# A change to a kernel

A Trainium2 kernel in raw Bass. Each change is traced through the code before it is run; then its result is given, and at the end why.

## The inputs

From the reference program:

~~~python
kernel_name = 'mk_xattn_ffn_d1_seqx_r8_828e6c'
~~~

The reference program's inputs, by name, type and shape:

~~~text
x: float32 [64, 128, 128]
ctx_768: float32 [64, 77, 96]
L0_xattn_q_w: float32 [128, 128]
L0_xattn_q_b: float32 [128]
L0_xattn_kv_w: float32 [96, 256]
L0_xattn_kv_b: float32 [256]
L0_xattn_proj_w: float32 [128, 128]
L0_xattn_proj_b: float32 [128]
L0_ffn_gamma: float32 [128]
L0_ffn_beta: float32 [128]
L0_ffn_router_w: float32 [8, 128]
L0_ffn_W1: float32 [8, 128, 512]
L0_ffn_W2: float32 [8, 512, 128]
~~~

## The kernel

This version passes the check below. Parts that the changes do not touch are left out, as marked.

~~~python
from contextlib import ExitStack
import concourse.bass as bass
from concourse import mybir
F = mybir.dt.float32
R = mybir.dt.float32r
U32 = mybir.dt.uint32
ALU = mybir.AluOpType
ACT = mybir.ActivationFunctionType
AX = mybir.AxisListType
NB, S, D = 64, 128, 128
CS, CD = 77, 96
H, HD = 16, 8
E, FF = 8, 512
# ... lines 14 to 20 stand in the diff
TC = 4 * S
KC = 4 * CS
SCALE = float(HD) ** -0.5
EPS = 1e-5
TEMP = 1.5
N_LDW, N_LDV, N_CV = 6 * 16, 13 * 16, 15
SLOTS = "SC0 Pv2 ST0 ON SC1 Pv3 ST1 MT SC2 ST2 PR Pu0 OT SC3 ST3 Pu1"
class Sems:
    def __init__(self, nc, ctx):
        self.nc, self.ctx, self.made = nc, ctx, {}
    def __getitem__(self, name):
        if name not in self.made:
            self.made[name] = self.ctx.enter_context(self.nc.semaphore("s_" + name))
        return self.made[name]
class Waiter:
    def __init__(self, eng, sems):
        self.eng, self.sems, self.met = eng, sems, {}
    def wait_ge(self, name, value):
        if value > self.met.get(name, 0):
            self.met[name] = value
            self.eng.wait_ge(self.sems[name], value)
def stage_order():
    at = lambda c, *names: [(n, c) for n in names] if 0 <= c < NC else []
    gap = lambda n: [None] * n
    def front(c0, i):
        c, n = c0 + 1, c0 + 2
        if i == 0:
            return at(c, "CT", "CH", "CL", "XT", "XP")
        if i == 1:
            return at(c, "KP", "QP", "KH") + at(n, "LX") + at(c, "KL", "QH", "QL") + [None]
        if i == 2:
            two = [("KG", c, 0), ("KG", c, 1), ("KG", c, 2), ("KG", c, 3), ("QG", c, 0), ("QG", c, 1)]
            return (two if 0 <= c < NC else []) + at(n, "A0", "A1", "A2") + (at(n, "WP") if n == 0 else [])
        two = [("QG", c, 2), ("QG", c, 3)]
        return (two if 0 <= c < NC else []) + at(c, "VP") + at(n, "XH")
    def norms(c):
        return (at(c, "B0", "B1", "B2") + gap(5) + at(c, "B3") + gap(9) + at(c, "C0", "C1", "C2") + gap(5) + at(c, "C3")
                + at(c, "XR") + gap(12) + at(c, "XS", "ZT") + gap(4) + at(c, "ZH", "ZL"))
    def router(c):
        return (at(c, "RT") + gap(6) + at(c, "LT") + gap(1) + at(c, "LS") + gap(2) + at(c, "LE") + gap(3)
                + [("TP", c, k) for k in range(13)] + gap(1) + at(c, "RK") + gap(2) + [("TP", c, k) for k in range(13, 17)])
# ... lines 62 to 68 stand in the diff
    def counted(c):
# ... lines 70 to 81 stand in the diff
        for steps in tails:
            put(steps.pop(0) if steps else None)
    ok = lambda b: 0 <= b < NB
    for t in range(-8, NB + 4):
        c0, i = divmod(t, 4)
        if i == 1 and 0 <= c0 - 2 < NC:
            tails[0] += norms(c0 - 2)
        if i == 1 and 0 <= c0 - 3 < NC:
            tails[1] += router(c0 - 3)
        if t >= 4 and t % 6 == 4 and t // 6 < E:
            put(("WL", t // 6))
        if t >= 5 and t % 6 in (5, 0) and (t - 5) // 6 < E:
            put(("WS", (t - 5) // 6, 0 if t % 6 == 5 else 1))
        near = front(c0, i)
        steps = []
        if t % 2 == 1 and ok(t + 1):
            put(("KD", (t + 1) // 2))
        if t % 2 == 0 and ok(t):
            steps.append(("QD", t // 2))
        of = {"SC": ("SC", t), "ST": ("ST", t - 2), "Pv": ("PV", t - 3), "Pu": ("PV", t - 2), "ON": ("ON", t - 4),
              "MT": ("MT", t - 1), "PR": ("PR", t - 4), "OT": ("OT", t - 3)}
        for s in SLOTS.split():
            name, b = of[s[:2]]
            if ok(b):
                steps.append((name, b, int(s[2:])) if s[2:] else (name, b))
        n = max(len(steps), 1)
        fed = 0
        for k in range(n):
            if k < len(steps):
                put(steps[k])
            while near and fed < len(near) * (k + 1) // n:
                put(near[fed])
                fed += 1
            go()
        for step in near[fed:]:
            put(step)
# ... lines 118 to 128 stand in the diff
def bank_uses(order):
    uses, taken, n, late = {}, [0, 0, 0], 0, False
    for step in order:
        late = late or step[0] == "BT"
        if step[0] in BANKED:
            k = 2 if late else n % 3
            uses[step] = (k, taken[k])
            taken[k] += 1
# ... lines 137 to 152 stand in the diff
            out.append(("BT", u + 1))
        k2 = k - LAG
        if 0 <= k2 < 4 * NBLK:
            u2, f2 = divmod(k2, 4)
# ... lines 157 to 178 stand in the diff
        sems = Sems(nc, st)
        def tile(ctx, name, shape, dt=F, n=1):
            ts = [ctx.enter_context(nc.sbuf_tensor(f"{name}_{i}" if n > 1 else name, shape, dt)) for i in range(n)]
            return ts[0] if n == 1 else ts
        xs = nc.dram_tensor("xs", (E * AREA + (E - 1) * BLK, ROW), F, kind="Internal").ap()
        wsd = nc.dram_tensor("wsd", (E, 4, 128, 512), F, kind="Internal").ap()
        ys = nc.dram_tensor("ys", (2 * NB * S + (2 * E - 1) * BLK, D), F, kind="Internal").ap()
        res = nc.dram_tensor("res", (NB, S, D), F, kind="Internal").ap()
        xn = tile(st, "xn", [128, TC], F, 2)
        tri = tile(st, "tri", [128, 128])
        ones = tile(st, "ones", [128, 128])
        tri24 = tile(st, "tri24", [128, 24, 24])
        places = tile(st, "places", [128, 9])
        p512, eoff = places[:, 0:1], places[:, 1:9]
        eo2 = tile(st, "eo2", [128, 25])
        tokf = tile(st, "tokf", [128, 4], F, 2)
        dst = tile(st, "dst", [128, 4, 8])
        ws = tile(st, "ws", [128, 4, 512], R)
        idf = tile(st, "idf", [128, 128])
        selr = tile(st, "selr", [128, 16, 128], R)
        rwh, rwl = tile(st, "rw", [128, 128], R, 2)
# ... lines 200 to 203 left out
        xTh, xTl = tile(st, "xTs", [128, TC], R, 2)
# ... lines 205 to 213 left out
        zh, zl = tile(st, "zs", [128, TC], R, 2)
# ... lines 215 to 244 left out
        tab = tile(st, "tab", [128, NBLK, 10])
        padi = tile(st, "padi", [128, 8], U32)
        offi = tile(st, "offi", [128, NBLK], U32)
        ebi = tile(st, "ebi", [128, NBLK], U32)
# ... lines 249 to 251 left out
        qwh, qwl = tile(sa, "qws", [128, 128], R, 2)
        kwh, kwl = tile(sa, "kws", [CD, 128], R, 2)
# ... lines 254 to 260 left out
        ch, cl = tile(sa, "cs", [CD, KC], R, 2)
        qf = tile(sa, "qf", [128, TC])
        qh, ql = tile(sa, "qs", [128, TC], R, 2)
        kf = tile(sa, "kf", [128, KC])
        kh, kl = tile(sa, "ks", [128, KC], R, 2)
        qc = tile(sa, "qc", [128, 4, 4, S], R, 2)
        kc = tile(sa, "kc", [128, 4, 4, CS], R, 2)
        qd = tile(sa, "qd", [128, 2, 4, 4, S], R, 2)
        kd = tile(sa, "kd", [128, 2, 4, 4, CS], R, 2)
        v9 = tile(sa, "v9", [CS, 4 * H, 9], F, 2)
        P = tile(sa, "P", [CS, 4 * S], F, 4)
        mx = tile(sa, "mx", [128, 16], F, 2)
        nm = tile(sa, "nm", [16, 128], R, 2)
        osb = tile(sa, "osb", [128, 4, 128], F, 2)
        rd = tile(sa, "rd", [128, 16], F, 2)
        on = tile(sa, "on", [128, 128], F, 2)
        wr = tile(sa, "wr", [128, 2, 512], F, 2)
        oT = tile(sa, "oT", [128, 128], F, 2)
        sa.close()
        sb = ExitStack()
        xb = [xb0] + tile(sb, "xb", [128, 4, ROW], F, 2)
        cum = cum1, tile(sb, "cum2", [128, 24, 24])
        xnb = tile(sb, "xnb", [128, TC], F, 2)
        gh, gl = tile(sb, "gh", [128, TC], R, 2), tile(sb, "gl", [128, TC], R, 2)
# ... lines 285 to 292 stand in the diff
        w4 = tile(sb, "w4", [128, 4, 2], F, NYO + 4)
        to = tile(sb, "to", [128, 4], U32, NYO + 4)
        rr = tile(sb, "rr", [128, NC, TC])
        y0, y1 = tile(sb, "y0", [128, TC], F, 4), tile(sb, "y1", [128, TC], F, 4)
        sb.close()
# ... lines 298 to 307 stand in the diff
        hid = ps + pT
        W2v = W2.rearrange("e (k p) d -> e p k d", p=128)
        lines = lambda a, c: a[TC * c:TC * (c + 1), :].rearrange("(p q) d -> p (q d)", p=128)
        rows_out = out.rearrange("b n d -> (b n) d")
        rows_res = res.rearrange("b n d -> (b n) d")
        def bank(*step):
            s, n = uses[step]
            return pm[s], f"pm{s}", n
        def freed(*step):
            s, n = uses[step]
            return f"pm{s}", n + 1
        qc_done = lambda c, g: freed("QG", c, g)
        kc_done = lambda c, g: freed("KG", c, g)
        block = st.enter_context(nc.Block())
        @block.sync
        def _(eng):
            w = Waiter(eng, sems)
            def load(dst, src, name):
                eng.dma_start(dst, src).then_inc(sems[name], 16)
            def x_load(c):
                load(xin[c % 4][:, :, :], x[4 * c:4 * c + 4].rearrange("b n d -> n b d"), f"lx{c % 4}")
            def c_load(c):
                load(cin[c % 3][:, :, :], ctx_in[4 * c:4 * c + 4].rearrange("b m d -> m b d"), f"lc{c % 3}")
            def LX(c):
# ... lines 332 to 339 left out
            def sel_load(g):
                w.wait_ge("c_sel", g - 1)
                load(stg[g % 2][:, :, :], sel[:, 4 * g - 8:4 * g - 4, :], f"ld_sel{g % 2}")
            def XT(c):
# ... lines 344 to 346 left out
            def KD(p):
# ... lines 348 to 351 left out
                if p >= 2:
                    w.wait_ge("S", 8 * (p - 1))
                for j in range(4):
                    load(kd[s][32 * j:32 * j + 32, :, :, j, :].rearrange("p i g m -> p (i g) m").bitcast(F),
                         kc[c % 2][32 * j:32 * j + 32, i:i + 2, :, :].rearrange("p i g m -> p (i g) m").bitcast(F), f"kd{s}")
            def QD(p):
# ... lines 358 to 363 left out
                for j in range(4):
                    load(qd[s][32 * j:32 * j + 32, :, :, j, :].rearrange("p i g m -> p (i g) m").bitcast(F),
                         qc[c % 2][32 * j:32 * j + 32, i:i + 2, :, :].rearrange("p i g m -> p (i g) m").bitcast(F), f"qd{s}")
            def MT(b):
                p = b // 2
                w.wait_ge(*freed("MT", b))
                w.wait_ge(f"qd{p % 2}", 64 * (p // 2 + 1))
                load(qd[p % 2][24:25, b % 2, :, :, :].rearrange("p g j n -> p (g j) n").bitcast(F), nm[b % 2][:, :].bitcast(F),
                     f"nm{b % 2}")
            def XS(c):
                w.wait_ge("xr", 4 * c + 4)
                load(res[4 * c:4 * c + 4].rearrange("b n d -> n b d"), xr[c % 2][:, :, :], f"sx{c % 2}")
            def WL(e_):
                s = e_ % 2
                w.wait_ge("wlo", 2 * (e_ - 1))
                load(wr[s][:, 0, :], W1[e_], f"wr{s}")
                load(wr[s][:, 1, :].rearrange("p (k d) -> p k d", k=4), W2v[e_], f"wr{s}")
            def WS(e_, k):
                if k:
                    w.wait_ge("wlo", 2 * e_ + 2)
                    load(wsd[e_].rearrange("a p w -> p a w"), ws[:, :, :].bitcast(F), "wst")
            def many(src, lo, hi, top):
                return list(nc.values_load_multi_w_load_instructions(src[0:1, lo:hi], engines=[mybir.EngineType.SP], min_val=0,
                                                                     max_val=top)[1])
            def PD():
                w.wait_ge("padi", 1)
                for at in many(padi, 0, E, E * AREA - BLK):
                    load(xs[bass.ds(at, BLK), :].rearrange("(p q) w -> p (q w)", p=128),
                         spare[0:BLK, :].rearrange("(p q) w -> p (q w)", p=128), "pads")
            at_row, at_exp = {}, {}
            def BX(u):
                if u not in at_row:
                    w.wait_ge("tab", 1 if u < K1 else 2)
                    top = min(u + 4, K1 if u < K1 else NBLK)
                    at_row.update(zip(range(u, top), many(offi, u, top, E * AREA + (E - 2) * BLK)))
                    at_exp.update(zip(range(u, top), many(ebi, u, top, E - 1)))
                    for s in range(2):
                        w.wait_ge(f"sw{s}", 128 * ((NC - 2 - s) // 2 if u < K1 else NC // 2))
                    if u >= K1:
                        w.wait_ge("pads", 16 * (E + 1))
                if u == 1:
                    w.wait_ge(*freed("PR", NB - 1))
                w.wait_ge("bT", u - 2)
                w.wait_ge("w8", u - 2)
                load(flat(xb[u % 3]), xs[bass.ds(at_row[u], BLK), :].rearrange("(p q) w -> p (q w)", p=128), f"xb{u % 3}")
# ... lines 409 to 429 stand in the diff
                load(y1[k][:, :], lines(ys[NB * S:2 * NB * S], c), f"cb{k}")
            x_load(0)
            load(idf[:, :], ident, "ld_id")
            c_load(0)
            for dst, src in ((wst[:, 0, :], qw), (wst[0:CD, 1, :], kw), (wst[:, 2, 0:8], rwT), (cols[:, 0:1], qb),
                             (cols[:, 1:2], kb), (cols[:, 4:5], one24)):
                load(dst, src, "ld_w")
            for g in range(2):
                load(stg[g][:, :, :], sel[:, 8 + 4 * g:12 + 4 * g, :], f"ld_sel{g}")
            for dst, src in ((vwf[:, :], vw), (pwf[:, :], pw), (vbb[:, :], vb), (pbb[:, :], pb), (cols[:, 2:3], gam),
                             (cols[:, 3:4], bet), (iot[:, :, :], iota), (tri[:, :], cst[:, 0:128]),
                             (flat(tri24), cst[:, 128:704]), (places[:, :], cst[:, 704:713]),
                             (eo2[:, :], cst[:, 713:738]), (pair[0][:, 1, :], cst[:, 738:754]), (pair[1][:, 1, :], cst[:, 738:763])):
                load(dst, src, "ld_v")
# ... lines 444 to 450 stand in the diff
            for k in range(4):
                w.wait_ge(f"so{k}", 16 * (NC // 4))
        @block.tensor
        def _(eng):
            w = Waiter(eng, sems)
            def three(dst, wh, wl, xh_, xl, name):
                eng.matmul(dst, wl, xh_, start=True, stop=False)
                eng.matmul(dst, wh, xh_, start=False, stop=False)
                eng.matmul(dst, wh, xl, start=False, stop=True).then_inc(sems[name], 1)
            def XT(c):
                w.wait_ge("ld_id", 16)
                w.wait_ge("xh", 4 * c + 4)
                t, s, n = bank("XT", c)
                w.wait_ge(s, n)
                for i in range(4):
                    ins = eng.transpose(t[:, i * 128:(i + 1) * 128], xh[c % 2][:, i, :], idf[:, :])
                ins.then_inc(sems["xT"], 1)
            def QP(c):
                w.wait_ge("c_lo", 3)
                w.wait_ge(*freed("XT", c))
                t, s, n = bank("QP", c)
                w.wait_ge(s, n)
                three(t[:, :], qwh[:, :], qwl[:, :], xTh[:, :], xTl[:, :], "q")
# ... lines 474 to 481 left out
            def KP(c):
# ... lines 483 to 485 left out
                three(t[:, 0:KC], kwh[:, :], kwl[:, :], ch[:, :], cl[:, :], "k")
# ... lines 487 to 509 left out
            def SC(b, g):
# ... lines 511 to 514 left out
                eng.matmul(ps[k % 2][:, 0:KC], qc[c % 2][:, i, g, :], kd[p % 2][:, b % 2, g, :, :], start=True,
                           stop=True).then_inc(sems["S"], 1)
            def MT(b):
                w.wait_ge("mx", 4 * b + 4)
                t, s, n = bank("MT", b)
# ... lines 520 to 527 left out
            def PV(b, g):
# ... lines 529 to 534 left out
                for j in range(4):
                    ins = eng.matmul(po[32 * j:32 * j + 9, g * 128:(g + 1) * 128], v9[c % 2][:, i * H + 4 * g + j, :],
                                     P[k % 4][:, j * S:(j + 1) * S], start=True, stop=True)
# ... lines 538 to 562 left out
            def RT(c):
                w.wait_ge("zl", c + 1)
                t, s, n = bank("RT", c)
                w.wait_ge(s, n)
                three(t[:, :], rwh[:, :], rwl[:, :], zh[:, :], zl[:, :], "rt")
            def LT(c):
                w.wait_ge(*freed("RT", c))
# ... lines 570 to 581 left out
                ins = eng.matmul(t[:, 0:8], ones[:, :], tsum[c % 2][:, :], start=False, stop=True)
                if c in COUNTED:
                    w.wait_ge("tsum", c + 2)
                    ins = eng.matmul(t[:, 8:16], ones[:, :], tsum[(c + 1) % 2][:, :], start=True, stop=True)
                ins.then_inc(sems["rk"], 1)
            def TM(k):
                w.wait_ge("ta", 13 if k == 1 else 31)
                t, s, n = bank("TM", k)
                w.wait_ge(s, n)
                m = 10 * (K1 if k == 1 else NBLK - K1)
                eng.matmul(t[:, 0:m], ones[:, :], flat(diag)[:, 0:m], start=True, stop=True).then_inc(sems["tm"], 1)
            def BT(u):
                w.wait_ge(f"xb{u % 3}", 16 * (u // 3 + 1))
                w.wait_ge("pm1", before[1])
                w.wait_ge("xnb", u)
                w.wait_ge("yo", min(u - 2, K1))
                for q in range(4):
                    ins = eng.transpose(pm[1][:, q * 128:(q + 1) * 128], xb[u % 3][:, q, 0:128], idf[:, :])
# ... lines 600 to 613 stand in the diff
                    w.wait_ge("osb", NB)
                if f == 0:
# ... lines 616 to 624 stand in the diff
                    w.wait_ge("xnb", u + 3)
                else:
                    w.wait_ge("pm2", taken_a[2])
                    w.wait_ge("yo", u)
                for q in range(4):
                    ins = eng.transpose(pm[1 if u < K1 else 2][:, q * 128:(q + 1) * 128], yT[u % 2][:, q * 128:(q + 1) * 128], idf[:, :])
                ins.then_inc(sems["yX"], 1)
            w.wait_ge("c_v", N_CV)
            stages = {"XT": XT, "QP": QP, "CT": CT, "KP": KP, "QG": QG, "KG": KG, "VP": VP, "SC": SC, "MT": MT, "ST": ST, "PV": PV,
                      "OT": OT, "ON": ON, "PR": PR, "ZT": ZT, "RT": RT, "LT": LT, "RK": RK, "TM": TM, "BT": BT, "M1": M1, "M2": M2,
                      "YT": YT}
            for name, *at in order:
                if name in stages:
                    stages[name](*at)
        @block.scalar
        def _(eng):
            w = Waiter(eng, sems)
            def sel_copy(g):
                w.wait_ge(f"ld_sel{g % 2}", 16 * (g // 2 + 1))
                eng.copy(selr[:, (4 * g + 8) % 16:(4 * g + 8) % 16 + 4, :], stg[g % 2][:, :, :]).then_inc(sems["c_sel"], 1)
            def XT(c):
                t, s, _ = bank("XT", c)
                w.wait_ge("xT", c + 1)
                w.wait_ge("q", c)
                eng.copy(xTh[:, :], t[:, :]).then_inc(sems["xTh"], 1)
# ... lines 650 to 652 left out
            def QP(c):
                t, s, _ = bank("QP", c)
# ... lines 655 to 658 left out
            def CT(c):
                t, s, _ = bank("CT", c)
# ... lines 661 to 663 left out
                eng.copy(cf[c % 2][:, :], t[0:CD, 0:KC]).then_inc(sems[s], 1)
            def KP(c):
                t, s, _ = bank("KP", c)
# ... lines 667 to 672 left out
            def QG(c, g):
                if g % 2 == 0:
                    return
                t, s, _ = bank("QG", c, g)
                w.wait_ge("qc", 4 * c + g + 1)
                if c >= 2:
                    w.wait_ge("S", 16 * (c - 1))
                    for p in (2 * c - 4, 2 * c - 3):
                        w.wait_ge(f"qd{p % 2}", 64 * (p // 2 + 1))
                eng.copy(qc[c % 2][:, :, g, :], t[:, :].rearrange("p (i n) -> p i n", i=4)).then_inc(sems[s], 1)
            def KG(c, g):
                t, s, _ = bank("KG", c, g)
# ... lines 685 to 691 left out
            def MT(b):
                t, s, _ = bank("MT", b)
# ... lines 694 to 696 left out
                eng.copy(nm[b % 2][:, :], t[0:16, 0:128]).then_inc(sems[s], 1)
# ... lines 698 to 702 left out
            def PV(b, g):
# ... lines 704 to 708 left out
                eng.copy(osb[b % 2][:, :, :], po[:, :]).then_inc(sems["osb"], 1)
            def ON(b):
                t, s, _ = bank("ON", b)
                w.wait_ge("onT", b + 1)
                w.wait_ge("pr", b - 1)
                eng.copy(oT[b % 2][:, :], t[:, 0:128]).then_inc(sems[s], 1)
            def ZT(c):
                t, s, _ = bank("ZT", c)
# ... lines 717 to 721 left out
            def RT(c):
                t, s, _ = bank("RT", c)
                w.wait_ge("rt", c + 1)
                w.wait_ge("lT", c)
                eng.copy(lg[:, :], t[0:8, :]).then_inc(sems[s], 1)
            def LE(c):
                w.wait_ge(*freed("LT", c))
                eng.activation(sm[c % 2][:, 1, :, :], sm[c % 2][:, 0, :, :], ACT.Exp, scale=1.0 / TEMP).then_inc(sems["r2"], 1)
            def WS(e_, k):
                s = e_ % 2
                w.wait_ge(f"wr{s}", 32 * (e_ // 2 + 1))
                w.wait_ge("wst", 16 * e_)
                eng.copy(ws[:, 2 * k, :], wr[s][:, k, :]).then_inc(sems["whi"], 1)
            def BT(u):
                w.wait_ge(*freed("PR", NB - 1))
                w.wait_ge("bT", u + 1)
                w.wait_ge("gl", u - 1)
                eng.activation(xnb[u % 2][:, :], pm[1][:, :], ACT.Identity, bias=cols[:, 3:4], scale=cols[:, 2:3]).then_inc(sems["xnb"], 1)
            def M1(u, f):
                k = 4 * u + f
                t = hid[k % 4]
                w.wait_ge("M1", k + 1)
                w.wait_ge("sl", k - 2)
# ... lines 745 to 755 stand in the diff
        @block.vector
        def _(eng):
            w = Waiter(eng, sems)
            def stats(c, k, src, *i4):
                if c >= 1:
                    w.wait_ge(f"mv{k}", 4 * c)
                for i in i4:
                    eng.bn_stats(bst[:, k, i, :], src[:, i, :]).then_inc(sems[f"bst{k}"], 1)
            def aggr(c, k):
                w.wait_ge(f"bst{k}", 4 * c + 4)
                if c >= 2:
                    w.wait_ge(f"rs{k}", c - 1)
                    w.wait_ge(f"nm_{k}", c - 1)
                for i in range(4):
                    eng.bn_aggr(mv[c % 2][:, k, i, :], bst[:, k, i, :]).then_inc(sems[f"mv{k}"], 1)
            def A0(c):
                w.wait_ge(f"lx{c % 4}", 16 * (c // 4 + 1))
# ... lines 773 to 790 left out
            def XT(c):
                t, s, _ = bank("XT", c)
# ... lines 793 to 805 left out
            def CL(c):
                w.wait_ge("ch", c + 1)
                eng.tensor_tensor(cl[:, :], cf[c % 2][:, :], ch[:, :].bitcast(F), ALU.subtract).then_inc(sems["cl"], 1)
# ... lines 809 to 815 left out
            def QG(c, g):
                if g % 2:
                    return
                t, s, _ = bank("QG", c, g)
                w.wait_ge("qc", 4 * c + g + 1)
                if c >= 2:
                    w.wait_ge("S", 16 * (c - 1))
# ... lines 823 to 825 left out
            def VP(c):
                t, s, _ = bank("VP", c)
# ... lines 828 to 838 left out
            def SC(b, g):
                k = 4 * b + g
                w.wait_ge("S", k + 1)
# ... lines 842 to 844 left out
            def OT(b):
                t, s, _ = bank("OT", b)
# ... lines 847 to 855 left out
            def PR(b):
                c, i = b // 4, b % 4
                t, s, _ = bank("PR", b)
# ... lines 859 to 898 left out
            def TP(c, k):
# ... lines 900 to 904 left out
                elif k == 1:
                    ready(c, "r3")
                    eng.reciprocal(r[:, 2, :], r[:, 1, :]).then_inc(sems["router"], 1)
                elif k == 2:
# ... lines 909 to 911 left out
                elif k in (3, 4):
# ... lines 913 to 915 left out
                elif k in (5, 6):
# ... lines 917 to 919 left out
                elif k == 7:
                    ready(c, "r7")
                    eng.tensor_copy(if8[b][:, :, :], i8[b][:, :, :]).then_inc(sems["router"], 1)
                elif k == 8:
# ... lines 924 to 928 left out
                elif k == 9:
# ... lines 930 to 932 left out
                elif k == 10:
# ... lines 934 to 940 left out
                    eng.scalar_tensor_tensor(dst[:, :, :], oh[b][:, 1, :, :], float(NB * S),
                                             tokf[b][:, :].unsqueeze(2).to_broadcast([128, 4, 8]), ALU.mult,
                                             ALU.add).then_inc(sems["router"], 1)
                elif k == 11:
# ... lines 945 to 950 left out
                elif k == 12:
# ... lines 952 to 954 left out
                elif k == 13:
                    t, s, _ = bank("RK", c)
# ... lines 957 to 959 left out
                    if c == NC - 1:
# ... lines 961 to 963 left out
                elif k == 14:
# ... lines 965 to 967 left out
                elif k == 15:
# ... lines 969 to 974 left out
            def WS(e_, k):
                s = e_ % 2
                w.wait_ge("whi", 2 * e_ + k + 1)
                eng.tensor_tensor(ws[:, 2 * k + 1, :], wr[s][:, k, :], ws[:, 2 * k, :].bitcast(F),
                                  ALU.subtract).then_inc(sems["wlo"], 1)
            def TN(i, j):
# ... lines 981 to 985 left out
                elif j == 1:
# ... lines 987 to 992 left out
            def TA(k, j):
                x_ = k - 1
                n, m, nb = (16, 16, K1) if k == 1 else (24, 25, NBLK - K1)
                w.wait_ge("ta", 18 * x_ + j)
                step = lambda ins: ins.then_inc(sems["ta"], 1)
                if j == 0:
# ... lines 999 to 1003 left out
                    else:
                        step(eng.tensor_scalar(line[1][:, 1:2], p512[:, :], float(K1 * BLK), None, ALU.add))
                elif j == 1:
                    step(eng.tensor_tensor(segs[x_][:, :], span[x_][:, 8:8 + n], span[x_][:, 0:n], ALU.subtract))
                elif j == 2:
                    step(eng.tensor_tensor(cum[x_][:, :, :], tri24[:, 0:n, 0:n], segs[x_][:, :].unsqueeze(1).to_broadcast([128, n, n]),
                                           ALU.mult))
                elif j == 3:
                    step(eng.tensor_reduce(upto[x_][:, 1:n + 1], cum[x_][:, :, :], AX.X, ALU.add))
                elif j == 4:
                    step(eng.tensor_scalar(past[x_][:, 1:n + 1], upto[x_][:, 1:n + 1], p512[:, 0:1], None, ALU.is_le))
                elif j == 5:
# ... lines 1016 to 1018 left out
                elif j == 6:
# ... lines 1020 to 1022 left out
                elif j == 7:
                    step(eng.tensor_tensor(hot[x_][:, :], past[x_][:, 0:m], past[x_][:, 1:m + 1], ALU.subtract))
                elif j == 8:
                    step(eng.tensor_tensor(both[x_][:, :, :], pair[x_][:, :, :], hot[x_][:, :].unsqueeze(1).to_broadcast([128, 2, m]),
                                           ALU.mult))
                elif j == 9:
                    step(eng.tensor_reduce(line[x_][:, 0:2], both[x_][:, :, :], AX.X, ALU.add))
                elif j == 10:
                    step(eng.tensor_tensor(line[x_][:, 0:1], line[x_][:, 0:1], p512[:, :], ALU.add))
                elif j == 11:
                    step(eng.tensor_scalar(line[x_][:, 2:10], iot[:, 0, :], line[x_][:, 1:2], None, ALU.is_equal))
                elif j == 12:
                    step(eng.tensor_tensor(diag[:, 0:nb, :], line[x_][:, :].unsqueeze(1).to_broadcast([128, nb, 10]),
                                           idf[:, 0:nb].unsqueeze(2).to_broadcast([128, nb, 10]), ALU.mult))
                elif j == 13:
                    step(eng.tensor_scalar(left[:, 0, :], upto[0][:, 0:16], -1.0, float(K1 * BLK), ALU.mult, ALU.add))
                elif j == 14:
                    step(eng.scalar_tensor_tensor(left[:, 1, :], left[:, 0, :], 0.0, segs[0][:, :], ALU.max, ALU.min))
                elif j == 15:
                    step(eng.tensor_tensor(span[1][:, 0:8], left[:, 1, 0:8], left[:, 1, 8:16], ALU.add))
                elif j == 16:
# ... lines 1044 to 1046 left out
            def TE(k):
                t, s, _ = bank("TM", k)
                lo, hi = (0, K1) if k == 1 else (K1, NBLK)
# ... lines 1050 to 1054 left out
            def BT(u):
# ... lines 1056 to 1058 left out
                w.wait_ge(*freed("TM", 1 if u < K1 else 2))
                w.wait_ge("w4", u)
                eng.tensor_tensor(w8[:, :, :, :], xb[u % 3][:, :, 128:144].rearrange("p q (a e) -> p q a e", a=2),
                                  tab[:, u, 2:10].unsqueeze(1).unsqueeze(1).to_broadcast([128, 4, 2, 8]), ALU.mult).then_inc(sems["w8"], 1)
                w.wait_ge("xnb", u + 1)
                w.wait_ge("M1", 4 * (u - 1))
                eng.tensor_copy(gh[s][:, :], xnb[s][:, :]).then_inc(sems["gh"], 1)
                w.wait_ge("gh", u + 1)
                eng.tensor_tensor(gl[s][:, :], xnb[s][:, :], gh[s][:, :].bitcast(F), ALU.subtract).then_inc(sems["gl"], 1)
                w.wait_ge("w8", u + 1)
                if u >= NYO + 4:
                    w.wait_ge(f"ys{(u - 4) % NYO}", 64 * ((u - 4) // NYO))
                eng.tensor_reduce(w4[u % (NYO + 4)][:, :, :].rearrange("p q a -> p (q a)"), w8[:, :, :, :].rearrange("p q a e -> p (q a) e"),
                                  AX.X, ALU.add).then_inc(sems["w4"], 1)
                w.wait_ge("w4", u + 1)
                eng.tensor_copy(to[u % (NYO + 4)][:, :], w4[u % (NYO + 4)][:, :, 1]).then_inc(sems["to"], 1)
            def M1(u, f):
                k = 4 * u + f
                w.wait_ge("sf", k + 1)
                w.wait_ge("sh", k + 1)
# ... lines 1079 to 1084 stand in the diff
                eng.tensor_copy(yT[s][:, :], (pm[0], po)[s][:, :]).then_inc(sems["yT"], 1)
            def YT(u):
                s = u % 2
                w.wait_ge("yX", u + 1)
                w.wait_ge("w4", u + 1)
                if u >= NYO:
# ... lines 1091 to 1101 stand in the diff
            eng.memset(nhalf[:, :], -0.5).then_inc(sems["c_v"], 1)
            for i in range(2):
                eng.memset(v9[i][:, :, :], 1.0).then_inc(sems["c_v"], 1)
                eng.memset(osb[i][:, :, :], 0.0).then_inc(sems["c_v"], 1)
            eng.memset(ones[:, :], 1.0).then_inc(sems["c_v"], 1)
            eng.memset(msk[:, 0:2, :], 0.0).then_inc(sems["c_v"], 1)
            eng.memset(msum[:, 0:2, :], 0.0).then_inc(sems["c_v"], 1)
            eng.memset(mcum[:, 0, :], 0.0).then_inc(sems["c_v"], 1)
            for i in range(2):
                eng.memset(past[i][:, 0:1], 1.0).then_inc(sems["c_v"], 1)
                eng.memset(upto[i][:, 0:1], 0.0).then_inc(sems["c_v"], 1)
            eng.memset(past[1][:, 25:26], 0.0).then_inc(sems["c_v"], 1)
            eng.memset(span[0][:, 0:8], 0.0).then_inc(sems["c_v"], 1)
            w.wait_ge("ld_v", N_LDV)
            eng.tensor_scalar(tsum[0][:, :], eoff[:, :], 1.0 / 128, None, ALU.mult).then_inc(sems["tsum"], 1)
# ... lines 1117 to 1123 stand in the diff
        @block.gpsimd
        def _(eng):
            w = Waiter(eng, sems)
            def clear(i):
                eng.memset(kd[i][:, :, :, :, :].bitcast(F), 0.0).then_inc(sems["c_kd"], 1)
                eng.memset(qd[i][:, :, :, :, :].bitcast(F), 0.0).then_inc(sems["c_qd"], 1)
            def moments(c, k):
                b = c % 2
                w.wait_ge("c_v", N_CV)
                w.wait_ge(f"mv{k}", 4 * c + 4)
                eng.tensor_scalar(ve[b][:, k, :], mv[b][:, k, :, 1], EPS, None, ALU.add).then_inc(sems[f"ve{k}"], 1)
                eng.tensor_scalar(ng[b][:, k, :], mv[b][:, k, :, 0], -1.0, None, ALU.mult).then_inc(sems[f"nm_{k}"], 1)
                w.wait_ge(f"ve{k}", c + 1)
                eng.tensor_tensor(rs[b][:, k, :], ve[b][:, k, :], nhalf[:, :], ALU.pow).then_inc(sems[f"rs{k}"], 1)
            def apply(c, k, dst, src, name):
                b = c % 2
                w.wait_ge(f"rs{k}", c + 1)
                for i in range(4):
# ... lines 1142 to 1157 left out
            def B3(c):
                w.wait_ge("c_lo", 3)
                if c >= 2:
                    w.wait_ge("xr", 4 * (c - 1))
                    w.wait_ge("bst2", 4 * (c - 1))
                apply(c, 1, hh[c % 2], x1[c % 3], "hh")
            def C2(c):
                moments(c, 2)
            def C3(c):
                w.wait_ge("zT", c - 1)
                if c >= 2:
                    w.wait_ge(f"sw{c % 2}", 128 * (c // 2))
                apply(c, 2, zz[c % 2][:, :, 0:128], hh[c % 2], "zz")
            def XR(c):
                w.wait_ge("hh", 4 * c + 4)
                w.wait_ge("c_sel", 4)
                if c >= 2:
# ... lines 1175 to 1194 stand in the diff
                if name in stages:
                    stages[name](*at)
def _selectors():
    import numpy as np
    sel = np.zeros((128, 16, 128), np.float32)
    for kind, parts in enumerate(((0, 2), (1,), (0, 1), (2,))):
        for g in range(4):
            for j in range(4):
                for d in range(HD):
                    for p in parts:
                        sel[(4 * g + j) * HD + d, 4 * kind + g, 32 * j + 8 * p + d] = 1.0
    return sel
def _constants():
    import numpy as np
    tri = np.triu(np.ones((128, 128), np.float32), 1)
    line = np.arange(128, dtype=np.float32).reshape(128, 1)
    tri24 = np.tril(np.ones((24, 24), np.float32)).reshape(1, 576)
    off = np.arange(E, dtype=np.float32) * AREA
    rows = np.concatenate([tri24[0], [0.0], off, off, off, off, [E * AREA], np.tile(np.arange(E), 3), [E - 1]]).astype(np.float32)
    out = np.concatenate([tri, np.broadcast_to(rows, (128, len(rows)))], axis=1)
    out[:, 704:705] = line * BLK
    return out
def _tokens():
    import numpy as np
    own = np.arange(128).reshape(128, 1) + S * np.arange(4).reshape(1, 4)
    return own.astype(np.float32)
def _spare_rows():
    import numpy as np
    rows = np.zeros((E, BLK, ROW), np.float32)
    line = np.arange(BLK).reshape(BLK, 1)
    rows[0, :, 136:144] = 2 * NB * S + BLK * np.arange(E).reshape(1, E) + line
    for k in range(1, E):
        rows[k, :, 136:144] = 2 * NB * S + BLK * (E - 1 + k) + line
    return rows.reshape(E * BLK, ROW)
def kernel(**inputs):
# ... lines 1230 to 1234 left out
    rows = lambda a, n: np.broadcast_to(a.reshape(1, 128), (n, 128))
# ... lines 1236 to 1238 left out
    args = [
        ("x", i["x"]), ("ctx", i["ctx_768"]), ("qw", i["L0_xattn_q_w"]), ("qb", col(i["L0_xattn_q_b"])),
        ("kw", i["L0_xattn_kv_w"][:, 0:128]), ("kb", col(i["L0_xattn_kv_b"][0:128])),
        ("vw", i["L0_xattn_kv_w"][:, 128:256]), ("vb", rows(i["L0_xattn_kv_b"][128:256], CS)),
        ("pw", i["L0_xattn_proj_w"]), ("pb", rows(i["L0_xattn_proj_b"], 128)),
# ... lines 1244 to 1249 left out
    for name, a in args:
        a = np.ascontiguousarray(a)
        arrays[f"in_{name}"] = a
        aps.append(nc.dram_tensor(f"in_{name}", a.shape, mybir.dt.from_np(a.dtype), kind="ExternalInput").ap())
    o = nc.dram_tensor("out_0", (NB, S, D), F, kind="ExternalOutput").ap()
    xattn_moe(nc, *aps, o)
    r = run_bass_kernel_spmd(nc, [arrays], core_ids=[0])
    return r.results[0]["out_0"]
~~~

## The check

Each version is built for the chip and then run in the instruction-level simulator with its race detector on. The run must end, and the outputs must be finite and agree with the reference within bounds. A version can fail by a data race, a semaphore race, a deadlock, NaN or inf, wrong values, a read of memory that it has not written, or a refusal by the build. The simulator fills memory that was never written with NaN and refuses most reads of bytes that still belong to an earlier tile. The race detector takes semaphore waits and drains, with what follows from them, as order. Queue order serves between TensorE's matmuls and transposes, except in the row-tile case below; on another engine it does not order a compute instruction's write after an earlier compute instruction's read, whatever the distance. It also counts as data races, when nothing orders them, two engines on one PSUM bank and 32-partition quadrant, reads included; two matmuls from different row tiles of one tiling mode into one bank and quadrant; and two Pool instructions in which different Q7 cores both read or both write the same 16 partitions, the cores being counted from each operand's start partition. A wait on an engine's compute instruction covers its earlier compute instructions. Most reads of SBUF or PSUM bytes last written under another tensor's name are refused, padding included.

## Change 1, to the kernel above

~~~diff
--- before.py
+++ after.py
@@ -14,7 +14,7 @@
 BLK = 512
 NBLK = (2 * NB * S + E * (BLK - 1)) // BLK
 AREA = NB * S + BLK
-K1 = 14
+K1 = 18
 NYO = 8
 ROW = 144
 NC = NB // 4
@@ -62,7 +62,7 @@
     def rows(c):
         out = []
         for j in range(8):
-            out += [("SW", c, j)] + gap(5 if c < NC - 4 else 2 if c < NC - 2 else 0)
+            out += [("SW", c, j)] + gap(5 if c < NC - 4 else 2)
         return out
     def table(k):
         return ([("TA", k, j) for j in range(13)] + gap(3) + [("TM", k), ("TE", k)] + [("TA", k, j) for j in range(13, 18) if k == 1])
@@ -70,12 +70,16 @@
         i = COUNTED.index(c)
         return ([("PD",)] if c == NC - 1 else []) + [("TN", i, j) for j in range(3)] + {NC - 4: table(1), NC - 1: table(2)}.get(c, [])
     tails = [[], [], [], []]
-    out = []
+    out, blocks = [], False
+    scatters = []
     def put(step):
         if step:
             out.append(step)
             if step[:1] == ("TP",) and step[2] == 16:
-                tails[2] += gap(3) + rows(step[1])
+                if blocks:
+                    scatters.extend(("SW", step[1], j) for j in range(8))
+                else:
+                    tails[2] += gap(3) + rows(step[1])
             if step[:1] == ("TP",) and step[2] == 13 and step[1] in COUNTED:
                 tails[3] += counted(step[1])
     def go():
@@ -118,11 +122,27 @@
     tails[1] += gap(max(len(tails[0]) - len(tails[1]), 0) + 3) + router(NC - 2)
     tails[0] += norms(NC - 1)
     tails[1] += gap(max(len(tails[0]) - len(tails[1]), 0) + 5) + router(NC - 1)
+    blocks = True
+    scatters += [step for step in tails[2] if step]
+    tails[2] = []
+    results = []
     for step in expert_steps():
         put(step)
         if step[0] in ("M1", "M2"):
             go()
             go()
+        if step[0] == "YT":
+            results += [("SA", step[1], q) for q in range(4)]
+        if step[0] == "M1":
+            late = len(results) > 4 and step[1] >= K1 and step[2] == 3
+            for _ in range(2 if late else 1):
+                if scatters:
+                    put(scatters.pop(0))
+                elif results and step[1] >= 2 + results[0][1]:
+                    put(results.pop(0))
+        if step[0] == "YT" and step[1] == NBLK - 1:
+            for step in results:
+                put(step)
     return out
 COUNTED = (7, 11, 12, 15)
 BANKED = ("XT", "QP", "CT", "KP", "QG", "KG", "VP", "MT", "OT", "ON", "PR", "ZT", "RT", "LT", "RK", "TM")
@@ -137,16 +157,17 @@
             n += 1
     return uses, taken
 LAG = 3
+FIRST_SUM = 28
 def expert_steps():
-    out = [("BX", 0), ("BW1", 0), ("BW2", 0), ("BW1", 1), ("BW2", 1), ("BX", 1), ("BX", 2), ("BT", 0)]
-    rest, sent = list(range(NC)), 0
-    summed = {31: [0], 32: [1], 33: [2], 34: [3], 35: [4], 36: [5], 37: [6, 8], 38: [7, 9]}
+    out = [("BX", 0), ("BW1", 0), ("BW2", 0), ("BX", 1), ("BW1", 1), ("BW2", 1), ("BX", 2), ("BW1", 2), ("BW2", 2), ("BT", 0)]
+    rest = list(range(NC))
+    loaded = added = 0
     for k in range(4 * NBLK + LAG + 4):
         u, f = divmod(k, 4)
         if u < NBLK:
             out.append(("M1", u, f))
-            if f == 3 and u + 2 < NBLK:
-                out.append(("BW1", u + 2))
+            if f == 3 and u + 3 < NBLK:
+                out.append(("BW1", u + 3))
         if f == 0 and 0 <= u - 2 < NBLK:
             out.append(("YT", u - 2))
         if f == 1 and u + 1 < NBLK:
@@ -157,22 +178,22 @@
             out.append(("M2", u2, f2))
             if f2 == 3:
                 out.append(("YC", u2))
-                if u2 + 2 < NBLK:
-                    out.append(("BW2", u2 + 2))
-        if f == 1:
-            for _ in range(0 if u < 6 else 2 if u in (13, 17, 21, 25) else 1):
-                if sent < min(u - 1, NBLK):
-                    out.append(("SA", sent))
-                    sent += 1
-            if u >= 2 and rest:
-                out.append(("RL", rest.pop(0)))
+                if u2 + 3 < NBLK:
+                    out.append(("BW2", u2 + 3))
+        if f == 1 and u >= 2 and rest:
+            out.append(("RL", rest.pop(0)))
         if f == 2 and u + 3 < NBLK:
             out.append(("BX", u + 3))
-        if f == 3:
-            out += [("CB", j, c) for j, c in enumerate(sum(summed.values(), [])) if c in summed.get(u, [])]
-    done = sum(summed.values(), [])
-    out += [("SA", u) for u in range(sent, NBLK)]
-    return out + [("CB", j, c) for j, c in enumerate(done + list(range(len(done), NC))) if j >= len(done)]
+        if f == 3 and FIRST_SUM <= u < NBLK:
+            if loaded > added:
+                out.append(("YA", added))
+                added += 1
+            out.append(("YL", loaded))
+            loaded += 1
+    for c in range(loaded, NC):
+        out.append(("YL", c))
+        out.append(("YA", c - 1))
+    return out + [("YA", NC - 1)]
 def xattn_moe(nc, x, ctx_in, qw, qb, kw, kb, vw, vb, pw, pb, gam, bet, rwT, W1, W2, ident, sel, one24, iota, cst, tok, spare, out):
     st = ExitStack()
     with st:
@@ -285,8 +306,8 @@
         sf = tile(sb, "sf", [128, TC], F, 3)
         sh = tile(sb, "sh", [128, TC], R, 6)
         sl = tile(sb, "sl", [128, TC], R, 6)
-        w1 = ws[:, 0:2, :], tile(sb, "w1o", [128, 2, 512], R)[:, :, :]
-        w2 = ws[:, 2:4, :], tile(sb, "w2o", [128, 2, 512], R)[:, :, :]
+        w1 = [ws[:, 0:2, :]] + [t[:, :, :] for t in tile(sb, "w1o", [128, 2, 512], R, 2)]
+        w2 = [ws[:, 2:4, :]] + [t[:, :, :] for t in tile(sb, "w2o", [128, 2, 512], R, 2)]
         yT = tile(sb, "yT", [128, TC], F, 2)
         yo = tile(sb, "yo", [128, 4, 128], F, NYO)
         w8 = tile(sb, "w8", [128, 4, 2, 8], F)
@@ -298,10 +319,11 @@
         pt = lambda name, n: [st.enter_context(nc.psum_tensor(f"{name}{i}", [128, 512], F)) for i in range(n)]
         pm, ps, pT, po = pt("pm", 3), pt("ps", 2), pt("pt", 2), pt("po", 1)[0]
         order = stage_order()
-        scored, n = {}, 0
+        scored, layered, n, m = {}, {}, 0, 0
         for step in order:
             n += step[0] == "SC"
-            scored[step] = n
+            m += step[0] == "M1"
+            scored[step], layered[step] = n, m
         uses, taken_a = bank_uses(order)
         before = bank_uses(order[:order.index(("BT", 0))])[1]
         flat = lambda t: t[:, :, :].rearrange("p a b -> p (a b)")
@@ -409,21 +431,21 @@
             def BW1(u):
                 w.wait_ge("wst", 16 * E)
                 w.wait_ge("wlo", 2 * E)
-                w.wait_ge("M1", 4 * (u - 1))
+                w.wait_ge("M1", 4 * (u - 2))
                 if u == 1:
                     w.wait_ge(*freed("PR", NB - 1))
-                load(w1[u % 2].bitcast(F), wsd[bass.ds(at_exp[u], 1), 0:2].rearrange("e a p w -> p (e a) w"), f"w1{u % 2}")
+                load(w1[u % 3].bitcast(F), wsd[bass.ds(at_exp[u], 1), 0:2].rearrange("e a p w -> p (e a) w"), f"w1{u % 3}")
             def BW2(u):
-                w.wait_ge("M2", 4 * (u - 1))
-                load(w2[u % 2].bitcast(F), wsd[bass.ds(at_exp[u], 1), 2:4].rearrange("e a p w -> p (e a) w"), f"w2{u % 2}")
+                w.wait_ge("M2", 4 * (u - 2))
+                load(w2[u % 3].bitcast(F), wsd[bass.ds(at_exp[u], 1), 2:4].rearrange("e a p w -> p (e a) w"), f"w2{u % 3}")
             def RL(c):
                 w.wait_ge(*freed("PR", NB - 1))
                 w.wait_ge(f"sx{c % 2}", 16 * (c // 2 + 1))
                 load(rr[:, c, :], lines(rows_res, c), "rr")
-            def CB(j, c):
-                k = j % 4
-                w.wait_ge(f"so{k}", 16 * (j // 4))
-                last = K1 + 13 if c < 8 else K1 + 18 if c < 12 else NBLK - 1
+            def YL(c):
+                k = c % 4
+                w.wait_ge(f"so{k}", 16 * (c // 4))
+                last = K1 + 7 if c < 8 else K1 + 12 if c < 12 else NBLK - 1
                 for s in range(NYO):
                     w.wait_ge(f"ys{s}", 64 * ((last - s) // NYO + 1))
                 load(y0[k][:, :], lines(ys[0:NB * S], c), f"cb{k}")
@@ -444,7 +466,7 @@
             load(tokf[0][:, :], tok, "ld_t")
             load(xs[E * AREA:, :].rearrange("(p q) w -> p (q w)", q=4), spare[BLK:, :].rearrange("(p q) w -> p (q w)", q=4), "pads")
             w.wait_ge("ld_t", 16)
-            stages = {"LX": LX, "XT": XT, "KD": KD, "QD": QD, "MT": MT, "XS": XS, "WL": WL, "WS": WS, "PD": PD, "BX": BX, "BW1": BW1, "BW2": BW2, "RL": RL, "CB": CB}
+            stages = {"LX": LX, "XT": XT, "KD": KD, "QD": QD, "MT": MT, "XS": XS, "WL": WL, "WS": WS, "PD": PD, "BX": BX, "BW1": BW1, "BW2": BW2, "RL": RL, "YL": YL}
             for name, *at in order:
                 if name in stages:
                     stages[name](*at)
@@ -600,14 +622,14 @@
                 ins.then_inc(sems["bT"], 1)
             def M1(u, f):
                 k = 4 * u + f
-                w.wait_ge(f"w1{u % 2}", 16 * (u // 2 + 1))
+                w.wait_ge(f"w1{u % 3}", 16 * (u // 3 + 1))
                 w.wait_ge("gl", u + 1)
                 w.wait_ge("sh", k - 3)
                 fs = slice(f * 128, (f + 1) * 128)
-                three(hid[k % 4][:, :], w1[u % 2][:, 0, fs], w1[u % 2][:, 1, fs], gh[u % 2][:, :], gl[u % 2][:, :], "M1")
+                three(hid[k % 4][:, :], w1[u % 3][:, 0, fs], w1[u % 3][:, 1, fs], gh[u % 2][:, :], gl[u % 2][:, :], "M1")
             def M2(u, f):
                 k = 4 * u + f
-                w.wait_ge(f"w2{u % 2}", 16 * (u // 2 + 1))
+                w.wait_ge(f"w2{u % 3}", 16 * (u // 3 + 1))
                 w.wait_ge("sl", k + 1)
                 if k == 0:
                     w.wait_ge("pm0", before[0])
@@ -616,9 +638,9 @@
                     w.wait_ge("yT", u - 1)
                 t = (pm[0], po)[u % 2]
                 fs = slice(f * 128, (f + 1) * 128)
-                eng.matmul(t[:, :], w2[u % 2][:, 1, fs], sh[k % 6][:, :], start=(f == 0), stop=False)
-                eng.matmul(t[:, :], w2[u % 2][:, 0, fs], sh[k % 6][:, :], start=False, stop=False)
-                eng.matmul(t[:, :], w2[u % 2][:, 0, fs], sl[k % 6][:, :], start=False, stop=(f == 3)).then_inc(sems["M2"], 1)
+                eng.matmul(t[:, :], w2[u % 3][:, 1, fs], sh[k % 6][:, :], start=(f == 0), stop=False)
+                eng.matmul(t[:, :], w2[u % 3][:, 0, fs], sh[k % 6][:, :], start=False, stop=False)
+                eng.matmul(t[:, :], w2[u % 3][:, 0, fs], sl[k % 6][:, :], start=False, stop=(f == 3)).then_inc(sems["M2"], 1)
             def YT(u):
                 w.wait_ge("yT", u + 1)
                 if u < K1:
@@ -745,11 +767,18 @@
                 eng.activation(sf[k % 3][:, :], t[:, :], ACT.Silu).then_inc(sems["sf"], 1)
                 w.wait_ge("M2", k - 5)
                 eng.activation(sh[k % 6][:, :], t[:, :], ACT.Silu).then_inc(sems["sh"], 1)
-            def CB(j, c):
-                w.wait_ge("yr", j + 1)
-                eng.dma_start(lines(rows_out, c), y0[j % 4][:, :]).then_inc(sems[f"so{j % 4}"], 16)
+            def YC(u):
+                if u < FIRST_SUM:
+                    return
+                w.wait_ge("yT", u)
+                w.wait_ge("M2", 4 * u + 4)
+                w.wait_ge("yX", u - 1)
+                eng.copy(yT[u % 2][:, :], (pm[0], po)[u % 2][:, :]).then_inc(sems["yT"], 1)
+            def YA(c):
+                w.wait_ge("yr", c + 1)
+                eng.dma_start(lines(rows_out, c), y0[c % 4][:, :]).then_inc(sems[f"so{c % 4}"], 16)
             stages = {"XT": XT, "QP": QP, "CT": CT, "KP": KP, "QG": QG, "KG": KG, "MT": MT, "ST": ST, "PV": PV, "ON": ON, "ZT": ZT,
-                      "RT": RT, "LE": LE, "WS": WS, "BT": BT, "M1": M1, "CB": CB}
+                      "RT": RT, "LE": LE, "WS": WS, "BT": BT, "M1": M1, "YC": YC, "YA": YA}
             for name, *at in order:
                 if name in stages:
                     stages[name](*at)
@@ -1079,6 +1108,8 @@
                 w.wait_ge("M2", k - 5)
                 eng.tensor_tensor(sl[k % 6][:, :], sf[k % 3][:, :], sh[k % 6][:, :].bitcast(F), ALU.subtract).then_inc(sems["sl"], 1)
             def YC(u):
+                if u >= FIRST_SUM:
+                    return
                 s = u % 2
                 w.wait_ge("M2", 4 * u + 4)
                 w.wait_ge("yX", u - 1)
@@ -1091,11 +1122,11 @@
                     w.wait_ge(f"ys{u % NYO}", 64 * (u // NYO))
                 eng.tensor_tensor(yo[u % NYO][:, :, :], pm[1 if u < K1 else 2][:, :].rearrange("p (q d) -> p q d", q=4),
                                   w4[u % (NYO + 4)][:, :, 0:1].to_broadcast([128, 4, 128]), ALU.mult).then_inc(sems["yo"], 1)
-            def CB(j, c):
-                k = j % 4
-                w.wait_ge(f"cb{k}", 32 * (j // 4 + 1))
+            def YA(c):
+                k = c % 4
+                w.wait_ge(f"cb{k}", 32 * (c // 4 + 1))
                 eng.tensor_tensor(y1[k][:, :], y1[k][:, :], y0[k][:, :], ALU.add).then_inc(sems["ya"], 1)
-                w.wait_ge("ya", j + 1)
+                w.wait_ge("ya", c + 1)
                 w.wait_ge("rr", 16 * NC)
                 eng.tensor_tensor(y0[k][:, :], y1[k][:, :], rr[:, c, :], ALU.add).then_inc(sems["yr"], 1)
             eng.memset(po[:, :], 0.0).then_inc(sems["c_v"], 1)
@@ -1117,7 +1148,7 @@
             stages = {"A0": A0, "A1": A1, "A2": A2, "WP": WP, "XT": XT, "QH": QH, "QL": QL, "CH": CH, "CL": CL, "KH": KH, "KL": KL,
                       "QG": QG, "VP": VP, "SC": SC, "OT": OT, "PR": PR, "B0": B0, "B1": B1, "B2": B2, "C0": C0, "C1": C1, "C2": C2,
                       "ZH": ZH, "ZL": ZL, "LT": LT, "LS": LS, "TP": TP, "WS": WS, "TN": TN, "TA": TA, "TE": TE, "BT": BT, "M1": M1,
-                      "YC": YC, "YT": YT, "CB": CB}
+                      "YC": YC, "YT": YT, "YA": YA}
             for name, *at in order:
                 if name in stages:
                     stages[name](*at)
@@ -1175,20 +1206,23 @@
                     w.wait_ge(f"sx{c % 2}", 16 * (c // 2))
                 for i in range(4):
                     eng.tensor_tensor(xr[c % 2][:, i, :], x1[c % 3][:, i, :], hh[c % 2][:, i, :], ALU.add).then_inc(sems["xr"], 1)
+            def pace(*step):
+                w.wait_ge("S", scored[step])
+                w.wait_ge("M1", layered[step])
             def SW(c, j):
                 b = c % 2
-                w.wait_ge("S", scored[("SW", c, j)])
+                pace("SW", c, j)
                 w.wait_ge("idx", c + 1)
                 w.wait_ge("wd", 2 * c + 2)
                 w.wait_ge("zz", 4 * c + 4)
                 at = bass.IndirectOffsetOnAxis(ap=idx[b][:, j:j + 1], axis=0)
                 eng.indirect_dma_start(out=xs, out_offset=at, in_=zz[b][:, j % 4, :], in_offset=None).then_inc(sems[f"sw{b}"], 16)
-            def SA(u):
+            def SA(u, q):
+                pace("SA", u, q)
                 w.wait_ge("yo", u + 1)
                 w.wait_ge("to", u + 1)
-                for q in range(4):
-                    at = bass.IndirectOffsetOnAxis(ap=to[u % (NYO + 4)][:, q:q + 1], axis=0)
-                    eng.indirect_dma_start(out=ys, out_offset=at, in_=yo[u % NYO][:, q, :], in_offset=None).then_inc(sems[f"ys{u % NYO}"], 16)
+                at = bass.IndirectOffsetOnAxis(ap=to[u % (NYO + 4)][:, q:q + 1], axis=0)
+                eng.indirect_dma_start(out=ys, out_offset=at, in_=yo[u % NYO][:, q, :], in_offset=None).then_inc(sems[f"ys{u % NYO}"], 16)
             clear(0)
             stages = {"A2": A2, "XH": XH, "XP": XP, "B2": B2, "B3": B3, "C2": C2, "C3": C3, "XR": XR, "SW": SW, "SA": SA}
             for name, *at in order:
~~~

### Trace

1. Hunks in order.
 - K1 goes from 14 to 18. NBLK = 20472//512 = 39.
 - `rows` gets a gap of 2 for the last chunks.
 - `stage_order`: scatters SW made in the block phase, and split result scatters ("SA",u,q), are fed one per M1 step (two at f=3 when `late`).
 - `expert_steps`: weights are fetched three blocks ahead; YL/YA replace CB, starting at FIRST_SUM=28.
 - `w1`/`w2` get a third buffer each, 2 × 4096 B more per partition.
 - `layered` counts M1 steps.
 - BW1/BW2 and the PE waits move to modulo 3. YL's `last` becomes K1+7, K1+12 or NBLK-1.
 - ACT gets YC for u≥28 and issues the output in YA. Vector skips those YC.
 - Pool gets `pace`.

2. K1. Blocks u<18 wait for `sw0` 128·7 and `sw1` 128·6, which is chunks 0 to 12, or 13312 entries. Full blocks hold at least 13312−8·511 = 9224 entries, hence at least 19 blocks. 18 fits. TM writes 180 and then 210 columns, within 512. Table 2 needs 21 diag rows, where it needed 25 before. `idf[:, 0:18]` is in range. YT uses pm1 for u<18 in both the PE and Vector code, and BT waits `yo` min(u-2,18), so YT(17) is evacuated before BT(20).

3. Are the SWs that BX(0) needs placed before any M1? Router(12) joins at t=61 and has 37 entries. Steps per t are 16, 17, 16, so TP(12,16) falls on the 4th go of t=63. Its tail has its last SW at pop 25. About 43 pops remain (13+12+11+5+2). SW(12,7) precedes the blocks, so BX(0) does not depend on M1.

4. Late scatters. Router(13) has 19 entries left at the block phase, router(14) ends at go 70 and router(15) at go 120. At the pop of step k≥3, 8+4(k−3) goes have run. SW(13) therefore takes k=6..13, SW(14) k=19..26 and SW(15) k=31..38. C3(15), on the same Pool queue, waits for `sw1` 128·7 and sits at go 57, after k=15, so SW(13) is ahead of it. BX(18), at k=62, needs all chunks, and they are out by k=38. Table 2 ends near go 140, well before that.

5. Result scatters. Pops go at k=14..18 (5), k=27..30 (4), then one per step from k=39. 42 are out at k=71, then 5 per block. Does YT(u), waiting `ys{u%8}` ≥ 64·(u//8), find SA(u−8) earlier? At k=4u+8 there are 4u−21 pops against 4u−28 needed. At u=8 the count is 11 against 4. BT(12) at k=45 needs SA(0), out by k=17. Every such wait points backwards in the order.

6. YL(0) is the exception worth following. It is put at k=115 on SP and waits for blocks up to 25, so SA(25,3), the 104th pop. Pops reach 102 at the end of u=29, so the 104th is at k=121 and paces on M1≥122. That is after YL(0) in the order. Is this a cycle?

7. While YL(0) waits, SP has already issued BX up to 31, BW1 up to 31 and BW2 up to 30. Vector stops at YA(0) (k=119) on `cb0`, and ACT stops there on `yr`. `sh` and `sl` both stand at 120. PE at k=120..123 needs `sh` ≥ 117..120, which is met. M1(30) needs `gl` 31 from BT(30) at k=117, also met. YT(28) needs `yT` 29 from ACT's YC(28) at k=118 and `yo` 28 from k=116: met. BT(31) needs xb31 and `xnb` 31, met. M2 up to k2=119 needs `sl` 120: met. PE first stops at M2 k2=120, after M1 k=123, with M1=124. Since 124 ≥ 122, SA(25,3) goes, YL(0) completes and the queues resume. It is a stall and no cycle, with two steps to spare.

8. Later sums. YL(8) at u=36 needs SA(30), pop 124, reached at k=137, before k=147. YL(11) onward follows YT(38), where all remaining results are put. `so` for YL(c) comes from YA(c−4), which is earlier in the order.

9. Is `last` large enough for the data? Chunks 0 to 7 have at most 16 full blocks, and 18 are taken. If table 1 takes those first, at most 8 partial blocks remain, K1..K1+7. Chunks 0 to 11 need at most (12288+4088)//512 = 31 blocks, and 31−18 = 13 ends at K1+12. The segment order sits in left-out lines of TN and TA, so this rests on that order.

10. Buffers of weights. BW1(u) waits M1 ≥ 4(u−2), the last reader of slot u%3; BW2 is alike. Semaphore values 16(u//3+1) match one load per use. The new tiles are first loaded at u=1 and 2, behind BX(1)'s wait for the last PR on the same SP queue. `at_exp[u]` is set by BX(u) or an earlier BX, and BX(u) precedes BW1(u) in every case.

11. YC on ACT. It waits `yT` ≥ u before incrementing, so Vector's and ACT's increments are ordered. `yX` ≥ u−1 frees yT[u%2], and M2 at f=0 waits `yT` u−1 before rewriting pm0 or po. ACT reads fp32 PSUM and writes SBUF, which is legal; the Trainium skill's PSUM page counts two engines in one bank and quadrant at once as a collision, and the `M2` wait of 4u+4 keeps PE out.

12. YA: the `ya` wait orders y1's write before its read, and y0's read before its write. Reloads of y0/y1 wait for `so`. Ys counts of 64 per block stay exact because YT(u+8) waits for the slot.

13. The SBUF total cannot be formed from the printed tiles; the tiles of `sb` grow by 8 KiB, which stays a risk. The riskiest access is YL(0)'s early wait; it is closed by PE's `w.wait_ge("sh", k - 3)`, which lets M1 reach 124. No fault was found, so a pass is forecast.

Verdict before the run: it passes the check (chance of passing: 75 in 100).

### Result

The version passed the check.

## Why change 1 passed

A near version deadlocked:

~~~text
DeadlockException: Deadlock detected!
simulate(): machine quiescent with 30 timeline(s) still parked — deadlock:
  core 0 I-11173: parked on SemWait { wait: SyncWait { sync_type: semaphore, id: 123, ant_name: Some("s_pm0"), wait_mode: sem_ge_imm, wait_value: Some(2), wait_reg: None }, receive_overhead_ns: 7 }
  core 0 I-15488: parked on SemWait { wait: SyncWait { sync_type: semaphore, id: 214, ant_name: Some("s_mv0"), wait_mode: sem_ge_imm, wait_value: Some(8), wait_reg: None }, receive_overhead_ns: 35 }
[cut]
~~~

From that version to this one (the hunks that bear on the fault; 3 others are left out):

~~~diff
--- before.py
+++ after.py
@@ -187,12 +187,12 @@
         if f == 3 and FIRST_SUM <= u < NBLK:
             if loaded > added:
-                out.append(("CA", added))
+                out.append(("YA", added))
                 added += 1
-            out.append(("CL", loaded))
+            out.append(("YL", loaded))
             loaded += 1
     for c in range(loaded, NC):
-        out.append(("CL", c))
-        out.append(("CA", c - 1))
-    return out + [("CA", NC - 1)]
+        out.append(("YL", c))
+        out.append(("YA", c - 1))
+    return out + [("YA", NC - 1)]
 def xattn_moe(nc, x, ctx_in, qw, qb, kw, kb, vw, vb, pw, pb, gam, bet, rwT, W1, W2, ident, sel, one24, iota, cst, tok, spare, out):
     st = ExitStack()
@@ -443,5 +443,5 @@
                 w.wait_ge(f"sx{c % 2}", 16 * (c // 2 + 1))
                 load(rr[:, c, :], lines(rows_res, c), "rr")
-            def CL(c):
+            def YL(c):
                 k = c % 4
                 w.wait_ge(f"so{k}", 16 * (c // 4))
@@ -467,5 +467,5 @@
             load(xs[E * AREA:, :].rearrange("(p q) w -> p (q w)", q=4), spare[BLK:, :].rearrange("(p q) w -> p (q w)", q=4), "pads")
             w.wait_ge("ld_t", 16)
-            stages = {"LX": LX, "XT": XT, "KD": KD, "QD": QD, "MT": MT, "XS": XS, "WL": WL, "WS": WS, "PD": PD, "BX": BX, "BW1": BW1, "BW2": BW2, "RL": RL, "CL": CL}
+            stages = {"LX": LX, "XT": XT, "KD": KD, "QD": QD, "MT": MT, "XS": XS, "WL": WL, "WS": WS, "PD": PD, "BX": BX, "BW1": BW1, "BW2": BW2, "RL": RL, "YL": YL}
             for name, *at in order:
                 if name in stages:
~~~

The easiest place to break was a step name. Each engine runs `if name in stages: stages[name](*at)` over one shared `order`, so a name reaches every engine whose table holds it; that rule comes from the code. `front` already emits `at(c, "CT", "CH", "CL", "XT", "XP")`, meant for Vector's `def CL(c):`, which subtracts `ch` from `cf`.

The near version called the sum loader `CL` and entered `"CL": CL` in SP's table. SP therefore ran the loader at the first attention `("CL", 0)`, where it needs `ys0` ≥ 64·(25//8+1) = 256. No result scatter exists yet, so SP parks with later loads such as `("LX", 1)` behind it.

The message shows the starved waiters: `s_mv0` ≥ 8, likely `moments(1, 0)` with 4·1+4, and `s_pm0` ≥ 2, likely Vector's `QH(0)`. It does not show SP's own wait among the lines kept.

Here `out.append(("YL", loaded))` and `"RL": RL, "YL": YL}` use a name that no printed attention step carries. `YA` is likewise unused elsewhere; `CA` had no printed clash, so that rename looks like tidying.

On a chip. No chip run of this version is shown, and a pass in the simulator leaves that open.

The trace in hindsight. Steps 6 and 7 decided the forecast: the 104th result scatter comes at k=121 and paces on M1 ≥ 122, while PE reaches 124. Those counts hold, as do 43 pops, go 57, go 120 and the 124th pop at k=137. One count is off: step 5's "then 5 per block" fails for u=37 and u=38, where `len(results) > 4` is false at f=3 (4 are left), so 4 go out in each; no later step rests on it, since the rest are put after YT(38).

What is missing is the risk that the near version shows: step 1 notes "YL/YA replace CB", and no step tests the new names against each engine's `stages` and `front`. Step 9 rested on left-out TN and TA lines, and step 13's space doubt on tiles not printed; the pass settles both for the check's inputs.

To carry over. When a change adds step names to an order that several engines dispatch by name, check each new name against every step already emitted and every engine's table, since a reused name runs the new routine at the old place too.
